# A change to a kernel

A Trainium2 kernel in raw Bass. Each change is traced through the code before it is run; then its result is given, and at the end why.

## The inputs

From the reference program:

~~~python
kernel_name = 'mk_macaron_d2_jaxref_r8_3c898a'
~~~

The reference program's inputs, by name, type and shape:

~~~text
L0_attn_x: float32 [4, 512, 128]
L0_attn_W_in: float32 [128, 512]
L0_attn_dw_kernel: float32 [4, 256]
L0_attn_pw_kernel: float32 [256, 256]
L0_attn_conv_bias: float32 [256]
L0_attn_W_x: float32 [256, 24]
L0_attn_W_dt: float32 [8, 256]
L0_attn_b_dt: float32 [256]
L0_attn_A_log: float32 [256, 8]
L0_attn_D: float32 [256]
L0_attn_W_out: float32 [256, 128]
L0_ffn_W_router: float32 [8, 128]
L0_ffn_W_gate: float32 [8, 512, 128]
L0_ffn_W_up: float32 [8, 512, 128]
L0_ffn_W_down: float32 [8, 128, 512]
L1_attn_Wq: float32 [128, 128]
L1_attn_bq: float32 [128]
L1_attn_Wk: float32 [128, 128]
L1_attn_bk: float32 [128]
L1_attn_Wv: float32 [128, 128]
L1_attn_bv: float32 [128]
L1_attn_Wo: float32 [128, 128]
L1_attn_bo: float32 [128]
L1_ffn_W_exp: float32 [128, 512]
L1_ffn_b_exp: float32 [512]
L1_ffn_up_weights: float32 [9, 256, 2, 2]
L1_ffn_up_bias: float32 [512]
L1_ffn_down_weights: float32 [9, 256, 2, 2]
L1_ffn_W_con: float32 [512, 128]
L1_ffn_b_con: float32 [128]
L1_ffn_down_bias: float32 [128]
~~~

## The kernel

This version passes the check below. Parts that the changes do not touch are left out, as marked.

~~~python
from contextlib import ExitStack
import concourse.bass as bass
from concourse import mybir
STAGES = 6
P = 128
ALU = mybir.AluOpType
ACT = mybir.ActivationFunctionType
# ... lines 8 to 13 stand in the diff
    NB = 4
    TPB = NT // NB
    L = TPB * P
    E = t["w_router"].shape[1]
    F = t["w_gate"].shape[2]
    FC = F // P
    DI = t["pw"].shape[2]
    C2 = DI // P
    NS = t["a_log"].shape[2]
    TAPS = t["dw"].shape[2]
    R = t["w_dt"].shape[0]
    HID = t["w_exp"].shape[1]
    HC = HID // P
    STG = t["up_w"].shape[0]
    NH = 16
    HD = D // NH
    GH = 4
    NG = NH // GH
# ... lines 32 to 37 stand in the diff
        def sb(name, shape, dt=F32):
            return ctx.enter_context(nc.sbuf_tensor(name, shape, dt))
        def sem(name):
            return ctx.enter_context(nc.semaphore(name))
        ps = ctx.enter_context(nc.psum_tensor("ps", [P, 8, 512], F32))
# ... lines 43 to 49 stand in the diff
        rs = sb("rs", [P, 2, TPB])
        ve = sb("ve", [P, TPB])
        mhalf = sb("mhalf", [P, TPB])
        ident = sb("ident", [P, P])
        ident_b = sb("ident_b", [P, P], BF16)
        ones = sb("ones", [P, P])
        wr = sb("wr", [P, E])
        wg = sb("wg", [P, E, F])
# ... lines 58 to 73 stand in the diff
                self.at = 0
            def take(self, count, pattern=None, **k):
                a = ar[:, self.at:self.at + count]
                self.at += count
                assert self.at <= ARENA, self.at
                return a.rearrange(pattern, **k) if pattern else a
        m = Arena()
# ... lines 81 to 86 stand in the diff
        vt_ = m.take(HID)
        wup = sb("wup", [P, HID])
        wdn = sb("wdn", [P, HC, D])
        bup = sb("bup", [P, HC])
        ubias = sb("ubias", [P, HC])
        ffbr = sb("ffbr", [1, 3, D])
        a_neg = sb("a_neg", [P, C2, NS])
# ... lines 94 to 100 stand in the diff
        wout = s.take(C2 * D, "p (c d) -> p c d", c=C2)
        wx3 = s.take(C2 * 96, "p (c r) -> p c r", c=C2)
        dA = s.take(C2 * NS * L, "p (c n l) -> p c n l", c=C2, n=NS)
        hs = s.take(C2 * NS * L, "p (c n l) -> p c n l", c=C2, n=NS)
# ... lines 105 to 114 left out
        r2 = s.take(L)
        hib = s.take(L // 2).bitcast(BF16)
# ... lines 117 to 122 stand in the diff
        dcol = sb("dcol", [P, C2])
        dwc = sb("dwc", [P, C2, TAPS])
# ... lines 125 to 142 left out
        on = a.take(TPB * D, "p (k e) -> p k e", k=TPB)
# ... lines 144 to 146 left out
        rden = a.take(TPB * GH, "p (k j) -> p k j", k=TPB)
        maskf = a.take(2 * P, "p (w d) -> p w d", w=2)
        maskb = sb("maskb", [P, 2, P], BF16)
# ... lines 150 to 155 stand in the diff
        moe_loaded = sem("moe_loaded")
        small_loaded = sem("small_loaded")
# ... lines 158 to 173 stand in the diff
        h_ready = sem("h_ready")
# ... lines 175 to 183 stand in the diff
        scan_loaded = sem("scan_loaded")
# ... lines 185 to 245 left out
        block = ctx.enter_context(nc.Block())
# ... lines 247 to 253 stand in the diff
            sp.dma_start(wd[:, :, :, :], t["w_down"]).then_inc(moe_loaded, 16)
            small = [(ubias[:, :], t["up_bias"]), (ffbr[:, 0, :], t["b_con"]), (ffbr[:, 1, :], t["down_bias"]),
                     (cbias[:, :], t["conv_bias"]), (bdt[:, :], t["b_dt"]), (dcol[:, :], t["dskip"]),
                     (dwc[:, :, :], t["dw"]), (wdt[:, :], t["w_dt"]), (a_neg[:, :, :], t["a_log"]),
                     (bqk[:, :], t["bqk"]), (abr[:, 0, :], t["bv"]), (abr[:, 1, :], t["bo"]),
# ... lines 259 to 278 stand in the diff
                                 (maskf, t["mask"])):
                    sp.dma_start(dst, src).then_inc(att_loaded, 16)
                sp.wait_ge(att_const, 2)
                sp.dma_start(ks[48:49, :, :], t["ones_row"]).then_inc(att_loaded, 16)
                for b in range(NB):
                    sp.wait_ge(part_vec, 2 * b + 2)
                    sp.wait_ge(part_act, 2 * b + 2)
                    sp.dma_start(qk_dram[b].rearrange("j w p l -> p j w l"), spl).then_inc(parts_stored, 16)
                    sp.wait_ge(parts_stored, 16 * (b + 1))
                    if b >= 1:
                        sp.wait_ge(pv_psum, NG * b)
# ... lines 290 to 294 left out
                    sp.wait_ge(m_copied, b + 1)
                    sp.dma_start(m_dram[b], mTs[0:NH, :]).then_inc(m_stored, 16)
                    sp.wait_ge(m_stored, 16 * (b + 1))
                    sp.dma_start(qs[48:49, :, :], m_dram[b].unsqueeze(0)).then_inc(m_loaded, 16)
            for b in range(NB):
                sp.wait_ge(x_done, b + 1)
                sp.dma_start(out_tiles[:, TPB * b:TPB * (b + 1), :],
                             x[:, TPB * b:TPB * (b + 1), :]).then_inc(out_stored, 16)
            sp.wait_ge(out_stored, 16 * NB)
        @block.gpsimd
        def _(pool):
            chain = [0]
            def link(ins):
                chain[0] += 1
                ins.then_inc(pool_chain, 1)
                pool.wait_ge(pool_chain, chain[0])
            def ln_rstd(n):
# ... lines 312 to 322 stand in the diff
                w = bw[:, k % 2, :].rearrange("p (n s o i) -> p n s o i", n=nb, s=strd, o=2)
                for q in range(parts):
                    np_ = P if q == 0 else 1
                    a_ = src[0:np_, q, :].rearrange("p (n o s) -> p n o s", n=nb, o=2)
                    d_ = dst[0:np_, q, :].rearrange("p (n o s) -> p n o s", n=nb, o=2)
                    t_ = vt_[0:np_, :].rearrange("p (n o s) -> p n o s", n=nb, o=2)
                    for o in range(2):
                        w0 = w[0:np_, :, :, o, 0] if up else w[0:np_, :, :, 0, o]
                        w1 = w[0:np_, :, :, o, 1] if up else w[0:np_, :, :, 1, o]
# ... lines 332 to 354 stand in the diff
                    nc.gpsimd.memset(va[:, :, :, :], 1.0)
                    nc.gpsimd.memset(ks[0:KR, :, :], 0.0).then_inc(att_const, 1)
                ln_rstd(n)
        @block.tensor
        def _(pe):
            def mm(o, l, r, first=True, last=True):
                return nc.tensor.matmul(o, l, r, start=first, stop=last)
            def turn(n):
                pe.wait_ge(xn_ready, n + 1)
# ... lines 364 to 418 stand in the diff
                pe.wait_ge(scan_loaded, 16 * 6)
                pe.wait_ge(scan_vec_ready, 1)
                for k in range(TAPS):
                    for c in range(C2):
                        ins = mm(ps[:, k // 2, (k % 2) * DI:(k % 2 + 1) * DI], wxs[:, k, c, :], pwt[:, c, :],
                                 first=(c == 0), last=(c == C2 - 1))
# ... lines 425 to 427 left out
                for b in range(NB):
                    turn(n0 + b)
                    pe.wait_ge(xnT_ready, n0 + b + 1)
# ... lines 431 to 451 left out
                    def ysum(j):
                        for c in range(C2):
                            pe.wait_ge(hc_ready, 8 * b + 2 * j + c + 1)
                            for q in range(2):
                                ins = mm(bank(c), ident[:, :], hs[:, c, 2 * j + q, :],
                                         first=(j == 0 and q == 0), last=False)
# ... lines 458 to 476 left out
                    for k in range(TPB):
                        for c in range(C2):
                            ins = mm(ps[:, 6, k * P:(k + 1) * P], yz[:, c, k * P:(k + 1) * P], wout[:, c, :],
                                     first=(c == 0), last=(c == 1))
# ... lines 481 to 500 left out
            def attend(n0):
                pe.wait_ge(att_loaded, 16 * 5)
                for b in range(NB):
# ... lines 504 to 518 left out
                    for j, (qt, h0, nh, pb) in enumerate(MAXSTEPS):
# ... lines 520 to 523 left out
                        for h in range(h0, h0 + nh):
                            k_ = 2 * (j % 3) + (h - h0) // pb
                            c_ = ((h - h0) % pb) * w_
# ... lines 527 to 536 left out
                    def scores(h):
# ... lines 538 to 576 left out
                    for k in range(TPB):
                        o_ = ps[:, 0, k * P:(k + 1) * P]
# ... lines 579 to 592 stand in the diff
                attend(4 * NB)
            if STAGES > 5:
                ffn(1, 5 * NB)
        @block.scalar
        def _(act):
            chain = [0]
            def link(ins):
                chain[0] += 1
                ins.then_inc(act_chain, 1)
                act.wait_ge(act_chain, chain[0])
            def take_turned(n, g):
                act.wait_ge(xn_turned, n + 1)
                nc.scalar.copy(xnT[:, g * L:(g + 1) * L], bank(7)).then_inc(xnT_ready, 1)
# ... lines 606 to 630 stand in the diff
                               ps[:, 0:2, :].rearrange("p k f -> p (k f)")).then_inc(cw_ready, 1)
                for b in range(NB):
                    take_turned(n0 + b, b)
# ... lines 634 to 639 left out
                    for c in range(C2):
                        act.wait_ge(z_psum, 2 * b + c + 1)
                        nc.scalar.activation(sz[:, c, :], bank(2 + c), ACT.Silu).then_inc(sz_ready, 1)
                    act.wait_ge(xd_psum, b + 1)
                    nc.scalar.copy(xdf[0:R, :], ps[0:R, 6, :]).then_inc(xd_act, 1)
                    nc.scalar.copy(hib[0:96, :], ps[0:96, 6, :]).then_inc(xd_act, 1)
                    nc.scalar.copy(xsb[0:32, :], ps[0:32, 6, :]).then_inc(xd_act, 1)
                    act.wait_ge(xd_vec, 2 * b + 1)
                    nc.scalar.copy(mib[0:96, :], r1[0:96, :]).then_inc(xd_act, 1)
                    nc.scalar.copy(xsb[32:64, :], r1[32:64, :])
                    act.wait_ge(xd_vec, 2 * b + 2)
                    nc.scalar.copy(xsb[64:96, :], r2[64:96, :]).then_inc(xs_ready, 1)
# ... lines 652 to 715 left out
        def _(dve):
            chain = [0]
            v = nc.vector
            def link(ins):
                chain[0] += 1
                ins.then_inc(vec_chain, 1)
                dve.wait_ge(vec_chain, chain[0])
            def norm(n, g):
                q = n % 2
                for k in range(TPB):
                    ins = v.bn_stats(st[:, q, k, :], x[:, TPB * g + k, :])
                link(ins)
                for k in range(TPB):
                    ins = v.bn_aggr(mv[:, q, k, :], st[:, q, k, :])
                ins.then_inc(ln_stats_ready, 1)
                dve.wait_ge(ln_rstd_ready, n + 1)
# ... lines 732 to 790 stand in the diff
                link(v.tensor_scalar(a_neg[:, :, :], a_neg[:, :, :], -1.0, None, ALU.mult))
                dve.wait_ge(scan_loaded, 16 * 6)
                for k in range(TAPS):
# ... lines 794 to 800 left out
                for b in range(NB):
                    norm(n0 + b, b)
                    dve.wait_ge(xd_act, 4 * b + 3)
                    v.tensor_tensor(r1[0:96, :], ps[0:96, 6, :], hib[0:96, :], ALU.subtract).then_inc(xd_vec, 1)
                    dve.wait_ge(xd_vec, 2 * b + 1)
                    dve.wait_ge(xd_act, 4 * b + 4)
                    v.tensor_tensor(r2[0:96, :], r1[0:96, :], mib[0:96, :], ALU.subtract).then_inc(xd_vec, 1)
                    for c in range(C2):
                        dve.wait_ge(sp_ready, 2 * b + c + 1)
                        v.scalar_tensor_tensor(dl[:, c, :], xb, 0.0, lb, ALU.max, ALU.add).then_inc(delta_ready, 1)
# ... lines 811 to 834 left out
                    xg = x[:, TPB * b:TPB * (b + 1), :].rearrange("p k d -> p (k d)")
                    v.tensor_tensor(xg, xg, bank(6), ALU.add).then_inc(scan_used, 1)
                    dve.wait_ge(scan_used, b + 1)
            def ffn(u, n0):
                for g in range(NB):
                    norm(n0 + g, g)
                for b in range(NB):
                    n = u * NB + b
                    dve.wait_ge(ff_o_psum, n + 1)
                    xg = x[:, TPB * b:TPB * (b + 1), :].rearrange("p k d -> p (k d)")
                    v.scalar_tensor_tensor(xg, bank(2 + b % 2), 0.5, xg, ALU.mult, ALU.add).then_inc(ff_o_used, 1)
                dve.wait_ge(ff_o_used, NB * (u + 1))
            def attend(n0):
                dve.wait_ge(att_loaded, 16 * 5)
                v.tensor_copy(maskb[:, :, :], maskf).then_inc(att_const, 1)
                for b in range(NB):
# ... lines 851 to 872 left out
                    for j, (qt, h0, nh, pb) in enumerate(MAXSTEPS):
# ... lines 874 to 876 left out
                        if pb == 1:
                            src = ps[:, k_:k_ + 2, 0:w_]
                        else:
                            src = ps[:, k_:k_ + 2, :].rearrange("p k (h f) -> p (k h) f", f=w_)
                        v.tensor_reduce(nm[:, qt, h0:h0 + nh], src, AX.X, ALU.max, negate=True).then_inc(max_used, 1)
                    for g in range(NG):
# ... lines 883 to 886 left out
                        for k in range(TPB):
                            ins = v.tensor_tensor(
                                on[:, k, 32 * g:32 * g + 32].rearrange("p (j e) -> p j e", j=GH), o4[:, k, :, 0:HD],
                                rden[:, k, :].unsqueeze(2).to_broadcast([P, GH, HD]), ALU.mult)
                        ins.then_inc(on_ready, 1)
                    dve.wait_ge(ao_psum, b + 1)
# ... lines 893 to 907 stand in the diff
                attend(4 * NB)
            if STAGES > 5:
                ffn(1, 5 * NB)
            for b in range(NB):
                v.memset(ve2[:, b:b + 1], 0.0).then_inc(x_done, 1)
def kernel(**inputs):
# ... lines 914 to 920 left out
    L, E, D = 512, 8, 128
# ... lines 922 to 942 left out
    arrays = {
# ... lines 944 to 949 stand in the diff
        "w_down": g["L0_ffn_W_down"].reshape(E, D, 4, 128).transpose(3, 0, 2, 1),
        "up_w": g["L1_ffn_up_weights"].reshape(9, -1),
# ... lines 952 to 985 left out
~~~

## The check

Each version is built for the chip and then run in the instruction-level simulator with its race detector on. The run must end, and the outputs must be finite and agree with the reference within bounds. A version can fail by a data race, a semaphore race, a deadlock, NaN or inf, wrong values, a read of memory that it has not written, or a refusal by the build. The simulator fills memory that was never written with NaN and refuses most reads of bytes that still belong to an earlier tile.

## Change 1, to the kernel above

~~~diff
--- before.py
+++ after.py
@@ -8,6 +8,7 @@
 AX = mybir.AxisListType
 F32 = mybir.dt.float32
 BF16 = mybir.dt.bfloat16
+I32 = mybir.dt.int32
 def macaron_kernel(nc, t, out):
     TOK, D = t["x"].shape
     NT = TOK // P
@@ -32,6 +33,11 @@
     SEG = [0, 512, 1024, 896]
     PTW = 1280
     EPS = 1e-5
+    CT = NT + 1
+    NST = 2 * NT + E - 1
+    LD0, LD1 = NST // 2 + 2, NST // 2 + 1
+    ST0, ST1 = NST // 2 + 1, NST // 2
+    SPARE = E * CT
     KR = 72
     assert D == P and L == 512 and TAPS == 4 and NS == 8 and R == 8
     with ExitStack() as ctx:
@@ -43,7 +49,7 @@
         def bank(k):
             return ps[:, k, :]
         x = sb("x", [P, NT, D])
-        xn = sb("xn", [P, 2, TPB, D])
+        xn = sb("xn", [P, NB, TPB, D])
         xnT = sb("xnT", [P, TOK])
         st = sb("st", [P, 2, TPB, 6])
         mv = sb("mv", [P, 2, TPB, 2])
@@ -58,16 +64,39 @@
         wu = sb("wu", [P, E, F])
         wd = sb("wd", [P, E, FC, D])
         r8 = sb("r8", [P, E])
-        lg = sb("lg", [P, NT, E])
-        ex = sb("ex", [P, NT, E])
-        oh = sb("oh", [P, 2, NT, E])
-        tmp8 = sb("tmp8", [P, NT, E])
-        red = sb("red", [P, 6, NT])
-        wt = sb("wt", [P, NT, E])
-        wtile = sb("wtile", [P, E])
-        ve2 = sb("ve2", [P, NB])
-        xt = sb("xt", [P, P])
-        ARENA = 29 * 1024
+        base8 = sb("base8", [P, E])
+        lane = sb("lane", [P, E])
+        first4 = sb("first4", [P, E, TPB])
+        steps = sb("steps", [P, E, CT - 1])
+        tnum = sb("tnum", [1, NST + 3, E])
+        before = sb("before", [P, P])
+        before_b = sb("before_b", [P, P], BF16)
+        ones_b = sb("ones_b", [P, P], BF16)
+        lg = sb("lg", [P, TPB, E])
+        oh = sb("oh", [P, 2, TPB, E])
+        sl = sb("sl", [P, TPB, E])
+        ohb = sb("ohb", [P, TPB, E], BF16)
+        red = sb("red", [P, 4, TPB])
+        cs4 = sb("cs4", [P, E, TPB])
+        pre4 = sb("pre4", [P, E, TPB])
+        cum = sb("cum", [P, E])
+        slots = sb("slots", [P, 2, NT], I32)
+        pads = sb("pads", [P, E], I32)
+        dm = sb("dm", [P, NT])
+        egate = sb("egate", [P, NT])
+        gates = sb("gates", [P, 2, NT])
+        gsum = sb("gsum", [P, NT])
+        cnt = sb("cnt", [P, 4, E])
+        cmp = sb("cmp", [P, E, CT - 1])
+        shift = sb("shift", [P, E])
+        slotf = sb("slotf", [P, 2 * NT])
+        rfix = sb("rfix", [P, 2 * NT])
+        dense = sb("dense", [P, 2 * NT], I32)
+        trow = sb("trow", [1, 3, NST + 3])
+        tabs = sb("tabs", [1, 2, NST + 3], I32)
+        zrow = sb("zrow", [P, D])
+        ve2 = sb("ve2", [P, NB + 1])
+        ARENA = 28 * 1024
         ar = sb("ar", [P, ARENA])
         class Arena:
             def __init__(self):
@@ -81,6 +110,12 @@
         sil = m.take(2 * F, "p (b f) -> p b f", b=2)
         hh = m.take(2 * F, "p (b f) -> p b f", b=2)
         hT = m.take(2 * F, "p (b f) -> p b f", b=2)
+        xg = m.take(2 * D, "p (b f) -> p b f", b=2)
+        xt = m.take(2 * P, "p (b f) -> p b f", b=2)
+        yt = m.take(2 * D, "p (b f) -> p b f", b=2)
+        rmsk = m.take(2 * NT * E, "p (s e) -> p s e", e=E)
+        tmsk = m.take(2 * (NST + 3) * E, "p (m j e) -> p m j e", m=2, e=E)[0:1]
+        yg = m.take(2 * 2 * TPB * D, "p (b k i d) -> p b k i d", b=2, k=2, i=TPB)
         bw = m.take(2 * 2 * HID, "p (b f) -> p b f", b=2)
         va_ = m.take(2 * HID, "p (b f) -> p b f", b=2)
         vb_ = m.take(2 * HID, "p (b f) -> p b f", b=2)
@@ -94,7 +129,6 @@
         s = Arena()
         pwt = s.take(C2 * DI, "p (c o) -> p c o", c=C2)
         wxT = s.take(C2 * P, "p (c d) -> p c d", c=C2)
-        wxs = s.take(TAPS * C2 * P, "p (k c d) -> p k c d", k=TAPS, c=C2)
         cw = s.take(TAPS * DI, "p (k o) -> p k o", k=TAPS)
         wz = s.take(DI)
         diagD = s.take(C2 * P, "p (c d) -> p c d", c=C2)
@@ -117,6 +151,8 @@
         mib = s.take(L // 2).bitcast(BF16)
         xsb = s.take(L // 2).bitcast(BF16)
         selb = sb("selb", [P, 2 * NS, P], BF16)
+        wxs = hs.rearrange("p c n l -> p (c n l)")[:, 4096:4096 + TAPS * C2 * P].rearrange(
+            "p (k c d) -> p k c d", k=TAPS, c=C2)
         self_ = hs.rearrange("p c n l -> p (c n l)")[:, 0:2 * NS * P].rearrange("p (j m) -> p j m", j=2 * NS)
         cbias = sb("cbias", [P, C2])
         bdt = sb("bdt", [P, C2])
@@ -150,6 +186,8 @@
         bqk = sb("bqk", [P, 4])
         abr = sb("abr", [1, 2, D])
         qk_dram = nc.dram_tensor("qk_parts", [NB, 3, 2, P, L], BF16, kind="Internal").ap()
+        xs_dram = nc.dram_tensor("slot_rows", [(SPARE + 1) * P, D], F32, kind="Internal").ap()
+        ys_dram = nc.dram_tensor("slot_results", [NST * P, D], F32, kind="Internal").ap()
         m_dram = nc.dram_tensor("row_maxima", [NB, NH, L], BF16, kind="Internal").ap()
         x_loaded = sem("x_loaded")
         const_loaded = sem("const_loaded")
@@ -158,16 +196,28 @@
         pool_chain = sem("pool_chain")
         vec_chain = sem("vec_chain")
         act_chain = sem("act_chain")
+        ident_ready = sem("ident_ready")
         ln_stats_ready = sem("ln_stats_ready")
         ln_rstd_ready = sem("ln_rstd_ready")
         xn_ready = sem("xn_ready")
         xn_turned = sem("xn_turned")
         xnT_ready = sem("xnT_ready")
         logits_ready = sem("logits_ready")
-        shifted_ready = sem("shifted_ready")
-        expl_ready = sem("expl_ready")
+        ohb_ready = sem("ohb_ready")
+        ranks_psum = sem("ranks_psum")
+        slots_ready = sem("slots_ready")
+        pads_ready = sem("pads_ready")
+        tables_ready = sem("tables_ready")
+        egate_ready = sem("egate_ready")
+        spare_zeroed = sem("spare_zeroed")
+        rows_stored = sem("rows_stored")
+        xg_loaded = [sem("xg_loaded_even"), sem("xg_loaded_odd")]
+        xg_turned = sem("xg_turned")
         xt_ready = sem("xt_ready")
-        wtile_ready = sem("wtile_ready")
+        y_ready = sem("y_ready")
+        y_stored = [sem("y_stored_even"), sem("y_stored_odd")]
+        yg_loaded = [sem("yg_loaded_even"), sem("yg_loaded_odd")]
+        combined = sem("combined")
         gate_ready = sem("gate_ready")
         up_ready = sem("up_ready")
         sil_ready = sem("sil_ready")
@@ -175,9 +225,8 @@
         h_turned = sem("h_turned")
         hT_ready = sem("hT_ready")
         down_done = sem("down_done")
-        y_used = sem("y_used")
         bw_loaded = [sem("bw_loaded_even"), sem("bw_loaded_odd")]
-        bw_used = sem("bw_used")
+        wcon_loaded = sem("wcon_loaded")
         fly_ready = sem("fly_ready")
         fly_turned = sem("fly_turned")
         ffn_w_ready = sem("ffn_w_ready")
@@ -247,7 +296,9 @@
         @block.sync
         def _(sp):
             sp.dma_start(x[:, :, :], x_tiles).then_inc(x_loaded, 16)
-            for dst, src in ((ident[:, :], t["ident"]), (wr[:, :], t["w_router"]), (r8[:, :], t["rank8"])):
+            for dst, src in ((ident[:, :], t["ident"]), (wr[:, :], t["w_router"]), (r8[:, :], t["rank8"]),
+                             (base8[:, :], t["base8"]), (lane[:, :], t["lane"]), (first4[:, :, :], t["first4"]),
+                             (steps[:, :, :], t["steps"]), (tnum[:, :, :], t["tnum"]), (before[:, :], t["before"])):
                 sp.dma_start(dst, src).then_inc(const_loaded, 16)
             sp.dma_start(wg[:, :, :], t["w_gate"]).then_inc(moe_loaded, 16)
             sp.dma_start(wu[:, :, :], t["w_up"]).then_inc(moe_loaded, 16)
@@ -259,20 +310,40 @@
                      (va_[:, 0, :], t["w_exp"]), (va_[0:1, 1, :], t["b_exp"])]
             for dst, src in small:
                 sp.dma_start(dst, src).then_inc(small_loaded, 16)
-            for k in range(2 * STG):
-                src = t["up_w"][k] if k < STG else t["down_w"][2 * STG - 1 - k]
-                if k >= 2:
-                    sp.wait_ge(bw_used, k - 1)
-                sp.dma_start(bw[:, k % 2, :], src.partition_broadcast(P)).then_inc(bw_loaded[k % 2], 16)
-                if k == STG - 1:
-                    sp.wait_ge(fly_turned, 1)
-                    sp.dma_start(va_[:, 0, :], t["w_conT"]).then_inc(small_loaded, 16)
+            def moe(u):
+                def load(j, q):
+                    r = sp.value_load(tabs[0:1, 1, bass.ds(j, 1)], min_val=0, max_val=SPARE)
+                    sp.dma_start(xg[:, q, :], xs_dram[bass.ds(r * P, P), :]).then_inc(xg_loaded[q], 16)
+                def store(j, q):
+                    sp.dma_start(ys_dram[bass.ds(j * P, P), :], yt[:, q, :]).then_inc(y_stored[q], 16)
+                t0, n0 = u * (NST + 1), u * NST
+                sp.wait_ge(tables_ready, u + 1)
+                sp.wait_ge(rows_stored, 16 * (2 * NT + E) * (u + 1))
+                sp.wait_ge(spare_zeroed, 16)
+                load(0, 0)
+                load(1, 1)
+                sp.wait_ge(xg_turned, t0 + 1)
+                load(2, 0)
+                with sp.Fori(1, NST, 2) as i:
+                    for j, q in ((i, 1), (i + 1, 0)):
+                        sp.wait_ge(xg_turned, j + (t0 + 1))
+                        load(j + 2, q)
+                        sp.wait_ge(y_ready, j + (n0 + 1))
+                        store(j - 1, 1 - q)
+                sp.wait_ge(y_ready, n0 + NST + 1)
+                store(NST - 1, 0)
+                sp.wait_ge(xg_loaded[0], 16 * LD0 * (u + 1))
+            sp.sem_inc(y_stored[0], 16)
+            sp.sem_inc(y_stored[1], 16)
+            moe(0)
             if STAGES > 1:
-                sp.wait_ge(y_used, NT)
-                sp.wait_ge(fly_turned, 2)
+                sp.wait_ge(combined, NB)
+                sp.wait_ge(fly_turned, 1)
                 for dst, src in ((pwt, t["pw"]), (wxT, t["wxT"]), (wz, t["wz"]), (wout, t["w_out"]),
                                  (wx3, t["w_x3"]), (self_[0:96], t["sel"])):
                     sp.dma_start(dst, src).then_inc(scan_loaded, 16)
+            if STAGES > 2:
+                moe(1)
             if STAGES > 4:
                 sp.wait_ge(ff_o_used, NB)
                 for dst, src in ((wq, t["wq"]), (wv, t["wv"]), (wo, t["wo"]), (cs, t["cossin"]),
@@ -312,11 +383,32 @@
                 pool.wait_ge(ln_stats_ready, n + 1)
                 link(nc.gpsimd.tensor_scalar(ve[:, :], mv[:, n % 2, :, 1], EPS, None, ALU.add))
                 nc.gpsimd.tensor_tensor(rs[:, n % 2, :], ve[:, :], mhalf[:, :], ALU.pow).then_inc(ln_rstd_ready, 1)
-            nc.gpsimd.memset(ones[:, :], 1.0)
-            nc.gpsimd.memset(vb_[:, :, :], 0.0)
-            link(nc.gpsimd.memset(mhalf[:, :], -0.5))
-            for g in range(NB):
-                ln_rstd(g)
+            def scatter(u, g):
+                pool.wait_ge(slots_ready, NB * u + g + 1)
+                for k in range(2):
+                    for i in range(TPB):
+                        nc.gpsimd.indirect_dma_start(
+                            xs_dram[:, :], bass.IndirectOffsetOnAxis(ap=slots[:, k, TPB * g + i:TPB * g + i + 1], axis=0),
+                            xn[:, g, i, :], None).then_inc(rows_stored, 16)
+            def pad(u):
+                pool.wait_ge(pads_ready, u + 1)
+                for e in range(E):
+                    nc.gpsimd.indirect_dma_start(
+                        xs_dram[:, :], bass.IndirectOffsetOnAxis(ap=pads[:, e:e + 1], axis=0),
+                        zrow[:, :], None).then_inc(rows_stored, 16)
+            def gather(u):
+                pool.wait_ge(y_stored[0], 16 * (ST0 * (u + 1) + 1))
+                pool.wait_ge(y_stored[1], 16 * (ST1 * (u + 1) + 1))
+                for g in range(NB):
+                    if NB * u + g >= 2:
+                        pool.wait_ge(combined, NB * u + g - 1)
+                    for k in range(2):
+                        for i in range(TPB):
+                            nc.gpsimd.indirect_dma_start(
+                                yg[:, g % 2, k, i, :], None, ys_dram[:, :],
+                                bass.IndirectOffsetOnAxis(ap=dense[:, NT * k + TPB * g + i:NT * k + TPB * g + i + 1],
+                                                          axis=0),
+                            ).then_inc(yg_loaded[g % 2], 16)
             def stage(k, strd, parts, src, dst, up):
                 nb = HID // (2 * strd)
                 pool.wait_ge(bw_loaded[k % 2], 16 * (k // 2 + 1))
@@ -332,23 +424,44 @@
                         nc.gpsimd.tensor_tensor(d_[:, :, o, :], a_[:, :, 0, :], w0, ALU.mult)
                         link(nc.gpsimd.tensor_tensor(t_[:, :, o, :], a_[:, :, 1, :], w1, ALU.mult))
                         link(nc.gpsimd.tensor_tensor(d_[:, :, o, :], d_[:, :, o, :], t_[:, :, o, :], ALU.add))
+            def load_stage(k):
+                src = t["up_w"][k] if k < STG else t["down_w"][2 * STG - 1 - k]
+                pool.dma_start(bw[:, k % 2, :], src.partition_broadcast(P)).then_inc(bw_loaded[k % 2], 16)
+            def fly(k0, parts, up):
+                load_stage(k0)
+                load_stage(k0 + 1)
+                src, dst = va_, vb_
+                for k in range(k0, k0 + STG):
+                    stage(k, 2 ** k if up else 2 ** (2 * STG - 1 - k), parts, src, dst, up)
+                    if k + 2 < k0 + STG:
+                        load_stage(k + 2)
+                    src, dst = dst, src
+            nc.gpsimd.memset(ones[:, :], 1.0)
+            nc.gpsimd.memset(vb_[:, :, :], 0.0)
+            nc.gpsimd.memset(zrow[:, :], 0.0)
+            link(nc.gpsimd.memset(mhalf[:, :], -0.5))
+            pool.dma_start(xs_dram[SPARE * P:(SPARE + 1) * P, :], zrow[:, :]).then_inc(spare_zeroed, 16)
+            for g in range(NB):
+                ln_rstd(g)
+                scatter(0, g)
+            pad(0)
             pool.wait_ge(small_loaded, 16 * 14)
-            src, dst = va_, vb_
-            for k in range(STG):
-                stage(k, 2 ** k, 2, src, dst, True)
-                pool.sem_inc(bw_used, 1)
-                src, dst = dst, src
-            link(nc.gpsimd.tensor_copy(wup[:, :], src[:, 0, :]))
-            pool.sem_inc(fly_ready, 1)
-            pool.wait_ge(fly_turned, 1)
-            pool.wait_ge(small_loaded, 16 * 15)
-            src, dst = va_, vb_
-            for k in range(STG, 2 * STG):
-                stage(k, 2 ** (2 * STG - 1 - k), 1, src, dst, False)
-                pool.sem_inc(bw_used, 1)
-                src, dst = dst, src
-            pool.sem_inc(fly_ready, 1)
-            for n in range(NB, NB * STAGES):
+            fly(0, 2, True)
+            nc.gpsimd.tensor_copy(wup[:, :], vb_[:, 0, :]).then_inc(fly_ready, 1)
+            gather(0)
+            for n in range(NB, NB * min(STAGES, 2)):
+                ln_rstd(n)
+            if STAGES > 2:
+                for g in range(NB):
+                    ln_rstd(2 * NB + g)
+                    scatter(1, g)
+                pad(1)
+                pool.dma_start(va_[:, 0, :], t["w_conT"]).then_inc(wcon_loaded, 16)
+                pool.wait_ge(wcon_loaded, 16)
+                fly(STG, 1, False)
+                pool.sem_inc(fly_ready, 1)
+                gather(1)
+            for n in range(3 * NB, NB * STAGES):
                 if n == 4 * NB:
                     pool.wait_ge(ff_o_used, NB)
                     nc.gpsimd.memset(qs[0:KR, :, :], 0.0)
@@ -364,55 +477,75 @@
                 if n >= 1:
                     pe.wait_ge(xnT_ready, n)
                 for k in range(TPB):
-                    ins = nc.tensor.transpose(ps[:, 7, k * P:(k + 1) * P], xn[:, n % 2, k, :], ident[:, :])
+                    ins = nc.tensor.transpose(ps[:, 7, k * P:(k + 1) * P], xn[:, n % NB, k, :], ident[:, :])
                 ins.then_inc(xn_turned, 1)
+            def pre(u, g, n0):
+                if NB * u + g >= 1:
+                    pe.wait_ge(slots_ready, NB * u + g)
+                turn(n0 + g)
+                pe.wait_ge(xnT_ready, n0 + g + 1)
+                for i in range(TPB):
+                    ins = mm(ps[:, 7, E * i:E * i + E], xnT[:, (TPB * g + i) * P:(TPB * g + i + 1) * P], wr[:, :])
+                ins.then_inc(logits_ready, 1)
+                pe.wait_ge(ohb_ready, NB * u + g + 1)
+                o2 = ohb[:, :, :].rearrange("p i e -> p (i e)")
+                mm(ps[:, 7, 32:32 + TPB * E], before_b[:, :], o2)
+                mm(ps[:, 7, 64:64 + TPB * E], ones_b[:, :], o2).then_inc(ranks_psum, 1)
             def moe(u, n0):
-                for g in range(NB):
-                    turn(n0 + g)
-                pe.wait_ge(xnT_ready, n0 + NB)
-                for i in range(NT):
-                    ins = mm(ps[:, 6, E * i:E * i + E], xnT[:, i * P:(i + 1) * P], wr[:, :])
-                ins.then_inc(logits_ready, 1)
+                t0, n1 = u * (NST + 1), u * NST
+                def expert(j):
+                    return pe.value_load(tabs[0:1, 0, bass.ds(j, 1)], min_val=0, max_val=E - 1)
+                def turn_x(q):
+                    nc.tensor.transpose(ps[:, 6, 0:P], xg[:, q, :], ident[:, :]).then_inc(xg_turned, 1)
+                def gate_up(j, q):
+                    pe.wait_ge(xt_ready, j + (t0 + 1))
+                    e = expert(j)
+                    mm(bank(q), xt[:, q, :], wg[:, bass.ds(e, 1), :].rearrange("p o f -> p (o f)")
+                       ).then_inc(gate_ready, 1)
+                    mm(bank(2 + q), xt[:, q, :], wu[:, bass.ds(e, 1), :].rearrange("p o f -> p (o f)")
+                       ).then_inc(up_ready, 1)
+                def turn_h(j, q):
+                    pe.wait_ge(h_ready, j + (n1 + 1))
+                    for f_ in range(FC):
+                        ins = nc.tensor.transpose(ps[:, 4, f_ * P:(f_ + 1) * P],
+                                                  hh[:, q, f_ * P:(f_ + 1) * P], ident[:, :])
+                    ins.then_inc(h_turned, 1)
+                def down(j, q):
+                    e = expert(j)
+                    pe.wait_ge(hT_ready, j + (n1 + 1))
+                    pe.wait_ge(y_ready, j + (n1 + 1))
+                    for f_ in range(FC):
+                        ins = mm(ps[:, 5, 0:D], hT[:, q, f_ * P:(f_ + 1) * P],
+                                 wd[:, bass.ds(e, 1), f_, :].rearrange("p o d -> p (o d)"), f_ == 0, f_ == FC - 1)
+                    ins.then_inc(down_done, 1)
                 pe.wait_ge(moe_loaded, 48)
-                pe.wait_ge(shifted_ready, u + 1)
-                with pe.Fori(0, NT) as i:
-                    s0 = u * NT * E + i * E
-                    pe.wait_ge(y_used, i + u * NT)
-                    pe.wait_ge(xt_ready, i + (u * NT + 1))
-                    for e in range(E + 2):
-                        if e < E:
-                            if e >= 2:
-                                pe.wait_ge(sil_ready, s0 + (e - 1))
-                            mm(bank(e % 2), xt[:, :], wg[:, e, :]).then_inc(gate_ready, 1)
-                            if e >= 2:
-                                pe.wait_ge(h_ready, s0 + (e - 1))
-                            mm(bank(2 + e % 2), xt[:, :], wu[:, e, :]).then_inc(up_ready, 1)
-                        if 1 <= e <= E:
-                            q = e - 1
-                            pe.wait_ge(h_ready, s0 + (q + 1))
-                            if q >= 2:
-                                pe.wait_ge(hT_ready, s0 + (q - 1))
-                            for f_ in range(FC):
-                                ins = nc.tensor.transpose(ps[:, 4 + q % 2, f_ * P:(f_ + 1) * P],
-                                                          hh[:, q % 2, f_ * P:(f_ + 1) * P], ident[:, :])
-                            ins.then_inc(h_turned, 1)
-                        if e >= 2:
-                            q = e - 2
-                            pe.wait_ge(hT_ready, s0 + (q + 1))
-                            for f_ in range(FC):
-                                ins = mm(ps[:, 6, 0:D], hT[:, q % 2, f_ * P:(f_ + 1) * P], wd[:, q, f_, :],
-                                         first=(q == 0 and f_ == 0), last=(q == E - 1 and f_ == FC - 1))
-                            ins.then_inc(down_done, 1)
-            def fly():
+                pe.wait_ge(xg_loaded[0], 16 * (LD0 * u + 1))
+                turn_x(0)
+                gate_up(0, 0)
+                pe.wait_ge(xg_loaded[1], 16 * (LD1 * u + 1))
+                turn_x(1)
+                turn_h(0, 0)
+                with pe.Fori(1, NST, 2) as i:
+                    for j, q in ((i, 1), (i + 1, 0)):
+                        gate_up(j, q)
+                        if q == 1:
+                            pe.wait_ge(xg_loaded[0], i * 8 + (8 + 16 * (LD0 * u + 1)))
+                        else:
+                            pe.wait_ge(xg_loaded[1], i * 8 + (8 + 16 * (LD1 * u + 1)))
+                        turn_x(1 - q)
+                        down(j - 1, 1 - q)
+                        turn_h(j, q)
+                down(NST - 1, 0)
+            def fly_up():
                 pe.wait_ge(fly_ready, 1)
                 for c in range(HC):
                     ins = mm(ps[:, 7, c:c + 1], vb_[0:1, 1, c * P:(c + 1) * P], ones[0:1, 0:1])
                 ins.then_inc(fly_turned, 1)
+                pe.wait_ge(ffn_w_ready, 1)
+            def fly_down():
                 pe.wait_ge(fly_ready, 2)
-                pe.wait_ge(ffn_w_ready, 1)
-                fin = vb_ if STG % 2 else va_
                 for c in range(HC):
-                    ins = nc.tensor.transpose(ps[:, 7, c * P:(c + 1) * P], fin[:, 0, c * P:(c + 1) * P], ident[:, :])
+                    ins = nc.tensor.transpose(ps[:, 7, c * P:(c + 1) * P], vb_[:, 0, c * P:(c + 1) * P], ident[:, :])
                 ins.then_inc(fly_turned, 1)
                 pe.wait_ge(ffn_w_ready, 2)
             def scan(n0):
@@ -579,14 +712,20 @@
                         mm(o_, ones[0:1, :], abr[0:1, 1, :], True, False)
                         ins = mm(o_, onT[:, k * P:(k + 1) * P], wo, False, True)
                     ins.then_inc(ao_psum, 1)
-            pe.wait_ge(const_loaded, 48)
+            pe.wait_ge(const_loaded, 16 * 9)
+            pe.wait_ge(ident_ready, 1)
             pe.wait_ge(small_loaded, 16 * 14)
+            for g in range(NB):
+                pre(0, g, 0)
             moe(0, 0)
-            fly()
+            fly_up()
             if STAGES > 1:
                 scan(NB)
             if STAGES > 2:
+                for g in range(NB):
+                    pre(1, g, 2 * NB)
                 moe(1, 2 * NB)
+                fly_down()
             if STAGES > 3:
                 ffn(0, 3 * NB)
             if STAGES > 4:
@@ -606,25 +745,24 @@
             def moe(u, n0):
                 for g in range(NB):
                     take_turned(n0 + g, g)
-                act.wait_ge(shifted_ready, u + 1)
-                nc.scalar.activation(ex[:, :, :], tmp8[:, :, :], ACT.Exp).then_inc(expl_ready, 1)
-                act.wait_ge(xnT_ready, n0 + NB)
-                with act.Fori(0, NT) as i:
-                    s0 = u * NT * E + i * E
-                    act.wait_ge(y_used, i + u * NT)
-                    nc.scalar.copy(xt[:, :], xnT[:, bass.ds(i * P, P)]).then_inc(xt_ready, 1)
-                    for e in range(E + 1):
-                        if e < E:
-                            act.wait_ge(gate_ready, s0 + (e + 1))
-                            if e >= 2:
-                                act.wait_ge(h_ready, s0 + (e - 1))
-                            nc.scalar.activation(sil[:, e % 2, :], bank(e % 2), ACT.Silu).then_inc(sil_ready, 1)
-                        if e >= 1:
-                            q = e - 1
-                            act.wait_ge(h_turned, s0 + (q + 1))
-                            if q >= 2:
-                                act.wait_ge(down_done, s0 + (q - 1))
-                            nc.scalar.copy(hT[:, q % 2, :], bank(4 + q % 2)).then_inc(hT_ready, 1)
+                act.wait_ge(pads_ready, u + 1)
+                nc.scalar.activation(egate[:, :], dm[:, :], ACT.Exp).then_inc(egate_ready, 1)
+                nc.scalar.preload_act_table(ACT.Silu)
+                t0, n1 = u * (NST + 1), u * NST
+                def copy_x(j, q):
+                    act.wait_ge(xg_turned, j + (t0 + 1))
+                    nc.scalar.copy(xt[:, q, :], ps[:, 6, 0:P]).then_inc(xt_ready, 1)
+                def tile(j, q):
+                    act.wait_ge(gate_ready, j + (n1 + 1))
+                    nc.scalar.activation(sil[:, q, :], bank(q), ACT.Silu).then_inc(sil_ready, 1)
+                    copy_x(j + 1, 1 - q)
+                    act.wait_ge(h_turned, j + (n1 + 1))
+                    nc.scalar.copy(hT[:, q, :], bank(4)).then_inc(hT_ready, 1)
+                copy_x(0, 0)
+                tile(0, 0)
+                with act.Fori(1, NST, 2) as i:
+                    tile(i, 1)
+                    tile(i + 1, 0)
             def scan(n0):
                 act.wait_ge(cw_psum, 1)
                 nc.scalar.copy(cw.rearrange("p k o -> p (k o)"),
@@ -732,59 +870,117 @@
                 if n >= 2:
                     dve.wait_ge(xn_turned, n - 1)
                 for k in range(TPB):
-                    ins = v.tensor_scalar(xn[:, q, k, :], x[:, TPB * g + k, :], mv[:, q, k, 0:1], rs[:, q, k:k + 1],
+                    ins = v.tensor_scalar(xn[:, g, k, :], x[:, TPB * g + k, :], mv[:, q, k, 0:1], rs[:, q, k:k + 1],
                                           ALU.subtract, ALU.mult)
                 ins.then_inc(xn_ready, 1)
+            def wide(a, n=E):
+                return a.unsqueeze(2).to_broadcast([P, TPB, n])
             def pick(k, scores):
+                r8w = r8[:, :].unsqueeze(1).to_broadcast([P, TPB, E])
                 link(v.tensor_reduce(red[:, k, :], scores, AX.X, ALU.max))
-                link(v.tensor_tensor(oh[:, k, :, :], scores, red[:, k, :].unsqueeze(2).to_broadcast([P, NT, E]),
-                                     ALU.is_equal))
-                link(v.tensor_tensor(oh[:, k, :, :], oh[:, k, :, :],
-                                     r8[:, :].unsqueeze(1).to_broadcast([P, NT, E]), ALU.mult))
+                link(v.tensor_tensor(oh[:, k, :, :], scores, wide(red[:, k, :]), ALU.is_equal))
+                link(v.tensor_tensor(oh[:, k, :, :], oh[:, k, :, :], r8w, ALU.mult))
                 link(v.tensor_reduce(red[:, 2 + k, :], oh[:, k, :, :], AX.X, ALU.max))
-                link(v.tensor_tensor(oh[:, k, :, :], oh[:, k, :, :],
-                                     red[:, 2 + k, :].unsqueeze(2).to_broadcast([P, NT, E]), ALU.is_equal))
-            def route(u):
-                dve.wait_ge(logits_ready, u + 1)
-                link(v.tensor_copy(lg[:, :, :], ps[:, 6, 0:NT * E].rearrange("p (i e) -> p i e", e=E)))
+                link(v.tensor_tensor(oh[:, k, :, :], oh[:, k, :, :], wide(red[:, 2 + k, :]), ALU.is_equal))
+            def pre(u, g, n0):
+                gt = slice(TPB * g, TPB * (g + 1))
+                norm(n0 + g, g)
+                dve.wait_ge(logits_ready, NB * u + g + 1)
+                link(v.tensor_copy(lg[:, :, :], ps[:, 7, 0:TPB * E].rearrange("p (i e) -> p i e", e=E)))
                 pick(0, lg[:, :, :])
-                v.tensor_tensor(tmp8[:, :, :], lg[:, :, :], red[:, 0, :].unsqueeze(2).to_broadcast([P, NT, E]),
-                                ALU.subtract).then_inc(shifted_ready, 1)
                 link(v.scalar_tensor_tensor(lg[:, :, :], oh[:, 0, :, :], -3.0e38, lg[:, :, :], ALU.mult, ALU.add))
                 pick(1, lg[:, :, :])
-                link(v.tensor_tensor(oh[:, 0, :, :], oh[:, 0, :, :], oh[:, 1, :, :], ALU.add))
-                dve.wait_ge(expl_ready, u + 1)
-                link(v.tensor_tensor(wt[:, :, :], oh[:, 0, :, :], ex[:, :, :], ALU.mult))
-                link(v.tensor_reduce(red[:, 4, :], wt[:, :, :], AX.X, ALU.add))
-                link(v.reciprocal(red[:, 5, :], red[:, 4, :]))
-                link(v.tensor_tensor(wt[:, :, :], wt[:, :, :], red[:, 5, :].unsqueeze(2).to_broadcast([P, NT, E]),
+                v.tensor_tensor(ohb[:, :, :], oh[:, 0, :, :], oh[:, 1, :, :], ALU.add).then_inc(ohb_ready, 1)
+                v.tensor_tensor(dm[:, gt], red[:, 1, :], red[:, 0, :], ALU.subtract)
+                if g == 0:
+                    link(v.tensor_copy(cum[:, :], base8[:, :]))
+                link(v.tensor_copy(cs4[:, :, 0], cum[:, :]))
+                dve.wait_ge(ranks_psum, NB * u + g + 1)
+                tot = ps[:, 7, 64:64 + TPB * E].rearrange("p (i e) -> p e i", e=E)
+                link(v.tensor_copy(cs4[:, :, 1:TPB], tot[:, :, 0:TPB - 1]))
+                flat = "p e i -> p (e i)"
+                link(v.tensor_tensor_scan(pre4[:, :, :].rearrange(flat), first4[:, :, :].rearrange(flat),
+                                          cs4[:, :, :].rearrange(flat), 0.0, ALU.mult, ALU.add))
+                v.tensor_tensor(cum[:, :], pre4[:, :, TPB - 1], tot[:, :, TPB - 1], ALU.add)
+                link(v.tensor_tensor(sl[:, :, :], pre4[:, :, :].rearrange("p e i -> p i e"),
+                                     ps[:, 7, 32:32 + TPB * E].rearrange("p (i e) -> p i e", e=E), ALU.add))
+                for k in range(2):
+                    link(v.tensor_tensor(oh[:, k, :, :], oh[:, k, :, :], sl[:, :, :], ALU.mult))
+                with nc.allow_low_precision(reason="slots are whole numbers below 2**24: exact"):
+                    v.tensor_reduce(slots[:, 0, gt], oh[:, 0, :, :], AX.X, ALU.add)
+                    v.tensor_reduce(slots[:, 1, gt], oh[:, 1, :, :], AX.X, ALU.add).then_inc(slots_ready, 1)
+            def tables(u):
+                link(v.tensor_tensor(pads[:, :], cum[:, :], lane[:, :], ALU.add))
+                c_ = [cnt[:, k, :] for k in range(4)]
+                link(v.tensor_copy(slotf[:, :], slots[:, :, :].rearrange("p k i -> p (k i)")))
+                link(v.memset(shift[:, :], 0.0))
+                link(v.tensor_tensor(c_[0], cum[:, :], base8[:, :], ALU.subtract))
+                link(v.tensor_tensor(cmp[:, :, :], c_[0].unsqueeze(2).to_broadcast([P, E, CT - 1]), steps[:, :, :],
+                                     ALU.is_gt))
+                link(v.tensor_reduce(c_[1], cmp[:, :, :], AX.X, ALU.add))
+                link(v.tensor_tensor_scan(c_[2], ones[:, 0:E], c_[1], 0.0, ALU.mult, ALU.add))
+                wide_ = [1, NST + 3, E]
+                link(v.tensor_tensor(tmsk[:, 0, :, :], tnum[:, :, :], c_[2][0:1, :].unsqueeze(1).to_broadcast(wide_),
+                                     ALU.is_ge))
+                link(v.tensor_tensor(tmsk[:, 1, :, :], tmsk[:, 0, :, :], c_[1][0:1, :].unsqueeze(1).to_broadcast(wide_),
                                      ALU.mult))
+                link(v.tensor_reduce(trow[:, 0, :], tmsk[:, 0, :, :], AX.X, ALU.add))
+                link(v.tensor_reduce(trow[:, 1, :], tmsk[:, 1, :, :], AX.X, ALU.add))
+                link(v.tensor_scalar(tabs[:, 0, :], trow[:, 0, :], float(E - 1), None, ALU.min))
+                link(v.tensor_tensor(trow[:, 1, :], tnum[:, :, 0], trow[:, 1, :], ALU.subtract))
+                link(v.scalar_tensor_tensor(trow[:, 2, :], trow[:, 0, :], float(CT), trow[:, 1, :],
+                                            ALU.mult, ALU.add))
+                v.tensor_scalar(tabs[:, 1, :], trow[:, 2, :], float(SPARE), None, ALU.min).then_inc(tables_ready, 1)
+                link(v.tensor_scalar(shift[:, 1:E], c_[1][:, 0:E - 1], float(P), float(-CT * P), ALU.mult, ALU.add))
+                wide_ = [P, 2 * NT, E]
+                link(v.tensor_tensor(rmsk[:, :, :], slotf[:, :].unsqueeze(2).to_broadcast(wide_),
+                                     base8[:, :].unsqueeze(1).to_broadcast(wide_), ALU.is_ge))
+                link(v.tensor_tensor(rmsk[:, :, :], rmsk[:, :, :], shift[:, :].unsqueeze(1).to_broadcast(wide_),
+                                     ALU.mult))
+                link(v.tensor_reduce(rfix[:, :], rmsk[:, :, :], AX.X, ALU.add))
+                link(v.tensor_tensor(dense[:, :], slotf[:, :], rfix[:, :], ALU.add))
+                v.memset(cs4[:, :, 0], 0.0).then_inc(pads_ready, 1)
             def moe(u, n0):
+                t0, n1 = u * (NST + 1), u * NST
+                def act_product(j, q):
+                    dve.wait_ge(sil_ready, j + (n1 + 1))
+                    dve.wait_ge(up_ready, j + (n1 + 1))
+                    v.tensor_tensor(hh[:, q, :], sil[:, q, :], bank(2 + q), ALU.mult).then_inc(h_ready, 1)
+                def result(j, q, stored):
+                    dve.wait_ge(down_done, j + (n1 + 1))
+                    dve.wait_ge(y_stored[q], stored)
+                    v.tensor_copy(yt[:, q, :], ps[:, 5, 0:D]).then_inc(y_ready, 1)
+                act_product(0, 0)
+                with dve.Fori(1, NST, 2) as i:
+                    act_product(i, 1)
+                    result(i - 1, 0, i * 8 + (8 + 16 * ST0 * u))
+                    act_product(i + 1, 0)
+                    result(i, 1, i * 8 + (8 + 16 * ST1 * u))
+                result(NST - 1, 0, 16 * (ST0 * u + NST // 2 + 1))
+                dve.wait_ge(egate_ready, u + 1)
+                link(v.tensor_scalar(gsum[:, :], egate[:, :], 1.0, None, ALU.add))
+                link(v.reciprocal(gsum[:, :], gsum[:, :]))
+                link(v.tensor_scalar(gates[:, 0, :], gsum[:, :], 0.5, None, ALU.mult))
+                link(v.tensor_tensor(gates[:, 1, :], gates[:, 0, :], egate[:, :], ALU.mult))
                 for g in range(NB):
-                    norm(n0 + g, g)
-                route(u)
-                with dve.Fori(0, NT) as i:
-                    s0 = u * NT * E + i * E
-                    v.tensor_copy(wtile[:, :], wt[:, bass.ds(i, 1), :].rearrange("p o e -> p (o e)")
-                                  ).then_inc(wtile_ready, 1)
-                    dve.wait_ge(wtile_ready, i + (u * NT + 1))
-                    for e in range(E):
-                        dve.wait_ge(sil_ready, s0 + (e + 1))
-                        dve.wait_ge(up_ready, s0 + (e + 1))
-                        if e >= 2:
-                            dve.wait_ge(h_turned, s0 + (e - 1))
-                        v.scalar_tensor_tensor(hh[:, e % 2, :], sil[:, e % 2, :], wtile[:, e:e + 1],
-                                               bank(2 + e % 2), ALU.mult, ALU.mult).then_inc(h_ready, 1)
-                    dve.wait_ge(down_done, s0 + E)
-                    xi = x[:, bass.ds(i, 1), :].rearrange("p o d -> p (o d)")
-                    v.scalar_tensor_tensor(xi, ps[:, 6, 0:D], 0.5, xi, ALU.mult, ALU.add).then_inc(y_used, 1)
-                dve.wait_ge(y_used, NT * (u + 1))
-            def fly():
+                    dve.wait_ge(yg_loaded[g % 2], 16 * 2 * TPB * (2 * u + g // 2 + 1))
+                    for k in range(2):
+                        for i in range(TPB):
+                            xi = x[:, TPB * g + i, :]
+                            ins = v.scalar_tensor_tensor(xi, yg[:, g % 2, k, i, :],
+                                                         gates[:, k, TPB * g + i:TPB * g + i + 1], xi,
+                                                         ALU.mult, ALU.add)
+                        if k == 0:
+                            link(ins)
+                    ins.then_inc(combined, 1)
+                    dve.wait_ge(combined, NB * u + g + 1)
+            def fly_up():
                 dve.wait_ge(small_loaded, 16 * 14)
                 dve.wait_ge(fly_turned, 1)
+                v.tensor_tensor(ffbr[:, 2, :], ffbr[:, 0, :], ffbr[:, 1, :], ALU.add)
                 v.tensor_tensor(bup[:, :], ps[:, 7, 0:HC], ubias[:, :], ALU.add).then_inc(ffn_w_ready, 1)
+            def fly_down():
                 dve.wait_ge(fly_turned, 2)
-                v.tensor_tensor(ffbr[:, 2, :], ffbr[:, 0, :], ffbr[:, 1, :], ALU.add)
                 v.tensor_copy(wdn[:, :, :].rearrange("p c d -> p (c d)"), bank(7)).then_inc(ffn_w_ready, 1)
             def scan(n0):
                 dve.wait_ge(aexp_ready, 1)
@@ -893,15 +1089,25 @@
                     xg = x[:, TPB * b:TPB * (b + 1), :].rearrange("p k d -> p (k d)")
                     v.tensor_tensor(xg, xg, bank(0), ALU.add).then_inc(ao_used, 1)
                     dve.wait_ge(ao_used, b + 1)
-            dve.wait_ge(const_loaded, 48)
+            dve.wait_ge(const_loaded, 16 * 9)
             dve.wait_ge(x_loaded, 16)
-            v.tensor_copy(ident_b[:, :], ident[:, :])
+            v.memset(ones_b[:, :], 1.0)
+            v.tensor_copy(before_b[:, :], before[:, :])
+            v.tensor_copy(ident_b[:, :], ident[:, :]).then_inc(ident_ready, 1)
+            v.memset(ve2[:, NB:NB + 1], 0.0).then_inc(y_ready, 1)
+            for g in range(NB):
+                pre(0, g, 0)
+            tables(0)
             moe(0, 0)
-            fly()
+            fly_up()
             if STAGES > 1:
                 scan(NB)
             if STAGES > 2:
+                for g in range(NB):
+                    pre(1, g, 2 * NB)
+                tables(1)
                 moe(1, 2 * NB)
+                fly_down()
             if STAGES > 3:
                 ffn(0, 3 * NB)
             if STAGES > 4:
@@ -944,6 +1150,12 @@
         "x": g["L0_attn_x"].reshape(-1, D),
         "ident": np.eye(128, dtype=f32),
         "rank8": np.broadcast_to(np.arange(E, 0, -1, dtype=f32), (128, E)),
+        "base8": np.broadcast_to(np.arange(E, dtype=f32) * (17 * 128), (128, E)),
+        "lane": np.broadcast_to(np.arange(128, dtype=f32)[:, None], (128, E)),
+        "first4": np.broadcast_to(np.arange(4) > 0, (128, E, 4)),
+        "steps": np.broadcast_to(np.arange(16, dtype=f32) * 128, (128, E, 16)),
+        "tnum": np.broadcast_to(np.arange(42, dtype=f32)[:, None], (1, 42, E)),
+        "before": np.triu(np.ones((128, 128), f32), 1),
         "w_router": g["L0_ffn_W_router"].T,
         "w_gate": g["L0_ffn_W_gate"].transpose(2, 0, 1),
         "w_up": g["L0_ffn_W_up"].transpose(2, 0, 1),
~~~

### Trace

1. The diff in order.
- Constants: NT=16, TPB=4, E=8 give CT=17, NST=39, LD0/LD1=21/20, ST0/ST1=20/19, SPARE=136.
- `xn` goes from 2 to NB slots, the routing buffers are replaced, and ARENA drops to 28K words.
- The m arena gains `xg, xt, yt, rmsk, tmsk, yg`. `wxs` moves into `hs`[4096:5120].
- DRAM `slot_rows` and `slot_results` and many semaphores are new.
- SP: six more constants; a loop of row loads and result stores; `bw` loads leave.
- Pool: scatter, pad, gather, `bw` loads, and the second butterfly after the scan.
- PE: `pre` (bank 7) and a per-slot-tile `moe` (banks 0-6).
- ACT and DVE: matching loops, `tables`, gates and combine. Host: new arrays.

2. Trip counts. `Fori(1, NST, 2)` gives i=1,3,...,37. SP loads 0,1,2, then j+2 for j=1..38, so 3..40: 21 even, 20 odd, which are LD0 and LD1. Table index 40 is inside 42. Stores are j-1=0..37 plus 38: 20 even, 19 odd, equal to ST0 and ST1. PE turns 0..39, which is 40 = NST+1, matching `t0`. Load 40 is never turned; `sp.wait_ge(xg_loaded[0], 16 * LD0 * (u + 1))` covers it.

3. PE load waits. At i=1, tile 2 needs two even loads: 8+8+16=32. Tile 3 needs two odd loads: 32. At i=37, tile 38 needs 20: 296+8+16=320. At u=1 the bases are 21 and 20 loads. SP reloads a slot only after `xg_turned >= j+t0+1`, so tile j has been read. Each xg semaphore therefore has one transfer in flight.

4. PSUM bank by bank.
- Bank 6: `turn_x(j+1)` follows `gate_up(j)`, which waited `xt_ready` j+1, so ACT has read it.
- Banks q and 2+q: before `gate_up(j+2)`, PE ran `turn_h(j+1)` on `h_ready`, after the product of j. Silu j is covered by `sil_ready`.
- Bank 4: `down(j-1)` waits `hT_ready` j before `turn_h(j)`.
- Bank 5: `down(j)` waits `y_ready >= j+n1+1`; the `ve2` memset supplies the first 1, and after 39 results it is 40, right for u=1.

5. SBUF slots. `hh[q]` for j is rewritten after `result(j-2)`, whose `down_done` follows `turn_h(j-2)`. `hT[q]` is rewritten after `h_turned` j+1, issued after `down(j-1)`; the Trainium skill's TensorE page has matmuls complete in program order. `xt` is rewritten after turn j+1, behind `gate_up(j-1)`. `sil[q]` is protected by PE's earlier `h_ready` wait before `gate_up(j)`.

6. Is `yt` reused before its store lands? Result 0 waits 16, met by `sp.sem_inc(y_stored[0], 16)`. Result 2 (i=3) waits 24+8=32: store 0 has landed. Result 38 waits 16*20: 19 stores plus the seed. Gather waits 16*21 and 16*20. The DMA page of the Trainium skill wants a DMA semaphore at 0 at first DMA use; this seed breaks that advice. Arithmetically the full 16 is still awaited, and no code shown rejects it. It remains a risk.

7. Routing, bank 7. `turn` fills it and ACT copies it out (`xnT_ready`). Logits land in 0:32, DVE copies them, and the rank matmuls wait `ohb_ready`. The next `turn` waits `slots_ready`, issued after `cum` and `sl` have read the bank. `ohb` is rewritten only after the next `logits_ready`, behind the rank matmuls. Each `start` clears bits, not data, so side-by-side results survive. No DVE op has two PSUM inputs.

8. Slot numbers. `before = triu(.,1)` gives the count over k<m. The scan with `first4`=0,1,1,1 starts at `cum` and adds the preceding totals. A region holds 2176 rows: at most 2048 tokens plus 128 pads, so real and pad rows are distinct. `first4` is boolean on the host; the conversion of `arrays` is left out and is not guessed at.

9. Tables. `steps` yields ceil(count/128), at most 16; the sum is at most 39. `tmsk` sums give expert and start tile, so row tile = 17e+(j-start). Past the end the sum is 8, the expert is clipped to 7 and the row tile to 136, zeroed by pool under `spare_zeroed`. Are partial tiles fully written? Pads reach 128 rows past each count, so yes. `shift` = 128*tiles(e-1)-2176 makes `dense` agree with stored tile order, and all 39 result tiles are written.

10. Same-engine reads. `dm` and `cum` are unlinked, but later links stand before their readers; VectorE is a strict FIFO. `slotf` reads `slots` after the linked `pads`. `zrow` is followed by the linked `mhalf` memset before the pool DMA. Gates and the k=0 combine are linked.

11. Scatter. `rows_stored` totals 32+8=40 per u, waited in full before any load. Scan norms rewrite `xn` only after DVE passed results built on those loads. SP's last `tabs` read precedes store 38, on which gather and then DVE depend before `tables(1)`. Gather waits `combined` g-1, the right predecessor of slot g%2; `yg_loaded` expects 8 transfers per group, 128*(2u+g//2+1).

12. Butterfly. Old `bw_used` waits go; pool issues load k+2 after stage k's links. At STG=9, loads 9 and 10 are the fifth odd and sixth even, matching `k // 2 + 1`. Nine stages end in `vb_`, as the PE reads. `w_conT` is loaded after scan work, with its own wait. Fly-up reads of `vb_` finish before the scan DMAs by `fly_turned >= 1`, and `yg` reads by `combined >= NB`. Could gather and fly deadlock? Pool runs fly first, gather second; PE and DVE need them in compatible places.

13. `wxs` in `hs`: it misses `self_` (0:2048) and ends at 5120 of 8192. The first `hs` scan follows from convolution data made with `cw`, which PE forms from `wxs`; the intermediate lines are left out.

14. Space. The m arena holds about 12.4K words. The scan arena loses exactly 1024 as ARENA does. The attention arena is partly unseen. `xn` grows 1024 words, cancelled by ARENA; small buffers grow by a few hundred words. The total cannot be formed. Int32 reductions sit under `allow_low_precision`; `value_load` bounds 0..136 match 137 row tiles.

15. Weighing: no fault appears. Riskiest is the dynamic `xs_dram` load against indirect scatters, closed by `sp.wait_ge(rows_stored, 16 * (2 * NT + E) * (u + 1))`. Residual risk is the seeded DMA semaphore, hidden arena sizes and builder rules. The forecast is a pass.

Verdict before the run: it passes the check (chance of passing: 75 in 100).

### Result

The version passed the check.

## Why change 1 passed

A near version failed with a data race:

~~~text
RaceCondition: Single-core race (core 0)
WRITE(slot_results) without proper synchronization with prior op WRITE(slot_results) that updates y_stored_odd to 304, but this WRITE only waited on y_stored_odd >= 288. Both are SDMA packets (numbered per (queue, engine) ring, over the whole run, in the order their producers registered them): prior is packets on HWDGE queue of SP (qSPDynamicHW) engines 0,1,2,3,4,5,6,7,8,9,10,11,12,13,14,15 (#101 on engine 0); current is packets on HWDGE queue of SP (qSPDynamicHW) engines 0,1,2,3,4,5,6,7,8,9,10,11,12,13,14,15 (#103 on engine 0): same ring (engine 0), but no packet from #101 up to (not includin [cut]
[cut]
~~~

From that version to this one (the hunks that bear on the fault; 6 others are left out):

~~~diff
--- before.py
+++ after.py
@@ -183,5 +188,5 @@
         qk_dram = nc.dram_tensor("qk_parts", [NB, 3, 2, P, L], BF16, kind="Internal").ap()
         xs_dram = nc.dram_tensor("slot_rows", [(SPARE + 1) * P, D], F32, kind="Internal").ap()
-        ys_dram = nc.dram_tensor("slot_results", [(SPARE + 1) * P, D], F32, kind="Internal").ap()
+        ys_dram = nc.dram_tensor("slot_results", [NST * P, D], F32, kind="Internal").ap()
         m_dram = nc.dram_tensor("row_maxima", [NB, NH, L], BF16, kind="Internal").ap()
         x_loaded = sem("x_loaded")
@@ -311,6 +316,5 @@
                     sp.dma_start(xg[:, q, :], xs_dram[bass.ds(r * P, P), :]).then_inc(xg_loaded[q], 16)
                 def store(j, q):
-                    r = sp.value_load(tabs[0:1, 1, bass.ds(j, 1)], min_val=0, max_val=SPARE)
-                    sp.dma_start(ys_dram[bass.ds(r * P, P), :], yt[:, q, :]).then_inc(y_stored[q], 16)
+                    sp.dma_start(ys_dram[bass.ds(j * P, P), :], yt[:, q, :]).then_inc(y_stored[q], 16)
                 t0, n0 = u * (NST + 1), u * NST
                 sp.wait_ge(tables_ready, u + 1)
@@ -403,5 +407,6 @@
                             nc.gpsimd.indirect_dma_start(
                                 yg[:, g % 2, k, i, :], None, ys_dram[:, :],
-                                bass.IndirectOffsetOnAxis(ap=slots[:, k, TPB * g + i:TPB * g + i + 1], axis=0),
+                                bass.IndirectOffsetOnAxis(ap=dense[:, NT * k + TPB * g + i:NT * k + TPB * g + i + 1],
+                                                          axis=0),
                             ).then_inc(yg_loaded[g % 2], 16)
             def stage(k, strd, parts, src, dst, up):
@@ -925,4 +932,12 @@
                                             ALU.mult, ALU.add))
                 v.tensor_scalar(tabs[:, 1, :], trow[:, 2, :], float(SPARE), None, ALU.min).then_inc(tables_ready, 1)
+                link(v.tensor_scalar(shift[:, 1:E], c_[1][:, 0:E - 1], float(P), float(-CT * P), ALU.mult, ALU.add))
+                wide_ = [P, 2 * NT, E]
+                link(v.tensor_tensor(rmsk[:, :, :], slotf[:, :].unsqueeze(2).to_broadcast(wide_),
+                                     base8[:, :].unsqueeze(1).to_broadcast(wide_), ALU.is_ge))
+                link(v.tensor_tensor(rmsk[:, :, :], rmsk[:, :, :], shift[:, :].unsqueeze(1).to_broadcast(wide_),
+                                     ALU.mult))
+                link(v.tensor_reduce(rfix[:, :], rmsk[:, :, :], AX.X, ALU.add))
+                link(v.tensor_tensor(dense[:, :], slotf[:, :], rfix[:, :], ALU.add))
                 v.memset(cs4[:, :, 0], 0.0).then_inc(pads_ready, 1)
             def moe(u, n0):
~~~

The easiest break was the result store. This version writes `ys_dram[bass.ds(j * P, P), :]`, so each of the 39 tiles has its own rows. The near version wrote `ys_dram[bass.ds(r * P, P), :]`, with `r` read from `tabs` and clipped to `SPARE` (136), so every step past the last used tile wrote the same spare rows.

The message's numbers fit stores 35 and 36. With the seed of 16, store 35 is the 18th odd one and brings `y_stored_odd` to 304. `result(35, 1)` waited 35*8+8 = 288, and store 36 inherits only that through `y_ready`. Its own wait covers `yt` of the other parity, so nothing orders the two writes. That this is the pair is likely; the message names no tiles. The deciding rule is in the message, and the Trainium skill's DMA page agrees: two DMAs on one queue are not ordered.

Dense rows need a dense gather index. `shift` = 128*tiles(e-1) − 2176 per expert, summed over `rmsk` into `rfix` and added to `slotf`, gives `dense`, which `gather` now uses. Rewriting the rows at u=1 is ordered by `sp.wait_ge(combined, NB)`. The spare tile is still loaded repeatedly, but only read there, after `spare_zeroed`.

The trace in hindsight. The forecast was right. Step 9 came nearest: `dense` matches stored tile order and the row tile past the end is 136. No step asked whether two stores share DRAM rows; step 6 treated the reuse of `yt`, the gather's waits and the seed, and step 15 named the `xs_dram` load as riskiest.

Step 14 is false in "m arena holds about 12.4K words": the printed takes sum to 11,424 (3072+768+256+672+2048+2048+2048+512). It still fits.

Steps 8, 13 and 14 rest partly on left-out lines. The result settles the checker's side of the seeded `y_stored`, the boolean `first4`, space and builder rules. The skill page's advice that a DMA semaphore be 0 at first use remains open for the chip, not run.

To carry over. When a padded loop stores tiles to DRAM at table-driven rows, check whether clipped indices make neighbouring stores hit the same rows, and whether any wait covers the earlier store's full count. A wait that guards the SBUF source slot of the same parity does not.
